# A change to a kernel

A Trainium2 kernel in raw Bass. Each change is traced through the code before it is run; then its result is given, and at the end why.

## The inputs

From the reference program:

~~~python
kernel_name = 'mk_gnn_ffn_d2_gnn_r8_b38b88'
~~~

The reference program's inputs, by name, type and shape:

~~~text
x: float32 [6250, 256]
src: int32 [206250]
dst: int32 [206250]
L0_gnn_Wq: float32 [256, 256]
L0_gnn_bq: float32 [256]
L0_gnn_Wk: float32 [256, 256]
L0_gnn_bk: float32 [256]
L0_gnn_Wv: float32 [256, 256]
L0_gnn_bv: float32 [256]
L0_gnn_Wo: float32 [256, 256]
L0_gnn_bo: float32 [256]
L0_ffn_gamma: float32 [256]
L0_ffn_beta: float32 [256]
L0_ffn_Wr: float32 [256, 8]
L0_ffn_br: float32 [8]
L0_ffn_W1: float32 [8, 256, 512]
L0_ffn_b1: float32 [8, 512]
L0_ffn_W2: float32 [8, 512, 256]
L0_ffn_b2: float32 [8, 256]
L1_gnn_w1: float32 [256, 128]
L1_gnn_b1: float32 [128]
L1_gnn_w2: float32 [128, 256]
L1_gnn_b2: float32 [256]
L1_gnn_gcn_w: float32 [256, 1]
L1_gnn_gcn_b: float32 [1]
L1_ffn_W1: float32 [256, 1024]
L1_ffn_b1: float32 [1024]
L1_ffn_Wg: float32 [1024, 8]
L1_ffn_bg: float32 [8]
L1_ffn_Wd: float32 [8, 1024, 256]
L1_ffn_bd: float32 [8, 256]
~~~

## The kernel

This version passes the check below. Parts that the changes do not touch are left out, as marked.

~~~python
from contextlib import ExitStack
import concourse.bass as bass
from concourse import mybir
F32 = mybir.dt.float32
BF16 = mybir.dt.bfloat16
I32 = mybir.dt.int32
I16 = mybir.dt.int16
ALU = mybir.AluOpType
ACT = mybir.ActivationFunctionType
AX = mybir.AxisListType
P = 128
N = 6250
D = 256
DC = D // P
HEADS, HD = 8, 32
E = 206250
NB = 50
FULL = N // P
TAIL = N - FULL * P
ET = -(-E // P)
ETAIL = E - (ET - 1) * P
CH = 16
CI = 104
NI = CH * CI
# ... lines 25 to 37 stand in the diff
        self.keep = ExitStack()
        self.taken = []
    def sem(self, name):
        self.taken.append(self.nc.alloc_semaphore(name=name))
        return self.taken[-1]
# ... lines 43 to 47 left out
def chained(engine, sem, start=0):
    count = [start]
    def link(instruction):
        count[0] += 1
        instruction.then_inc(sem, 1)
        engine.wait_ge(sem, count[0])
    return link
# ... lines 55 to 69 left out
def layernorm_stats(nc, st, name, x, stats, mean, rstd, tmp, inner=None):
    inner_done = st.sem(f"{name}_inner_done")
    stat_done = st.sem(f"{name}_stat_done")
    chain = st.sem(f"{name}_chain")
# ... lines 74 to 102 left out
        def _(act):
            act.wait_ge(var_ready, 1)
            nc.scalar.activation(tmp[:], rstd[:], ACT.Sqrt).then_inc(root_ready, 1)
def load_x(nc, st, name, x_dram, x):
    zeroed = st.sem(f"{name}_zeroed")
    loaded = st.sem(f"{name}_loaded")
    with nc.Block() as block:
        @block.vector
        def _(dve):
            nc.vector.memset(x[:, FULL:NB, :], 0.0).then_inc(zeroed, 1)
        @block.sync
        def _(sp):
            sp.dma_start(x[:, 0:FULL, :], x_dram[0:FULL * P, :].rearrange("(b p) d -> p b d", p=P)).then_inc(loaded, 16)
            sp.wait_ge(zeroed, 1)
            sp.dma_start(x[0:TAIL, FULL, :], x_dram[FULL * P:N, :]).then_inc(loaded, 16)
            sp.wait_ge(loaded, 32)
def project_qkv(nc, st, x, mean, rstd, ident, ones, weights, biases, q_all, kv_dram):
    with ExitStack() as ctx:
# ... lines 121 to 125 left out
        pt = ctx.enter_context(nc.psum_tensor("qkv_pt", [P, 2, 512], F32))
        pq = ctx.enter_context(nc.psum_tensor("qkv_pq", [P, 2, 512], F32))
# ... lines 128 to 135 left out
        stored = [st.sem(f"qkv_stored{k}") for k in range(2)]
        with nc.Block() as block:
# ... lines 138 to 185 left out
            def _(act):
                with act.Fori(0, NB // 2) as h:
                    b = h * 2
                    for k in range(2):
                        act.wait_ge(xt_psum, b + k + 1)
                        act.wait_ge(products, b)
                        nc.scalar.copy(xt[:, k, :], pt[:, k, 0:D]).then_inc(xt_ready, 1)
# ... lines 193 to 211 stand in the diff
        behind = sb("behind", [P, NB])
        many = sb("many", [P, FULL + 1])
# ... lines 214 to 220 left out
        table = sb("table", [P, IG, FULL + 1])
        got_row = sb("got_row", [P, IG, P], I32)
        got_col = sb("got_col", [P, IG, P], I32)
        rowf = sb("rowf", [P, IG, P])
        key = sb("key", [P, IG, P], I16)
# ... lines 226 to 234 stand in the diff
        counts_done = st.sem("it_counts_done")
        summed = st.sem("it_summed")
# ... lines 237 to 241 left out
        stored = st.sem("it_stored")
        NBLK = FULL + 1
# ... lines 244 to 269 stand in the diff
                        nc.gpsimd.indirect_dma_start(got[:, g, :], None, scratch[name],
                                                     bass.IndirectOffsetOnAxis(ap=tile_int[:, g:g + 1], axis=0)).then_inc(gathered, 16)
# ... lines 272 to 278 stand in the diff
                        pe.wait_ge(turned_out, n - 1)
                    of = rowf if n % 2 == 0 else colf
                    nc.tensor.transpose(turned[:, n % 2, 0:P], of[:, n // 2, :], ident[:]).then_inc(turned_ready, 1)
            @block.vector
# ... lines 283 to 295 stand in the diff
                link(nc.vector.tensor_scalar(behind[:], total[:, 0:NB], float(P - 1), None, ALU.add))
# ... lines 297 to 308 left out
                wide = [P, IG, NBLK]
# ... lines 310 to 330 left out
                for n in range(2 * IG):
# ... lines 332 to 343 stand in the diff
        kg = sb("kg", [P, RING, QUAD, D])
        index = sb("index", [P, RING, QUAD], I32)
# ... lines 346 to 351 stand in the diff
        index_ready = st.sem("sc_index_ready")
        hot_ready = st.sem("sc_hot_ready")
        hot_turned = st.sem("sc_hot_turned")
        hot_t_ready = st.sem("sc_hot_t_ready")
# ... lines 356 to 361 stand in the diff
            def _(pool):
                nc.gpsimd.memset(col[:, NI:NI + QUAD], 0).then_inc(index_ready, 1)
                nc.gpsimd.tensor_copy(index[:, 0, :], col[:, 0:QUAD]).then_inc(index_ready, 1)
                with pool.Fori(0, QUADS // RING) as s:
                    for u in range(RING):
# ... lines 367 to 369 left out
                        nc.gpsimd.tensor_copy(index[:, (u + 1) % RING, :],
                                              col[:, bass.ds((q + 1) * QUAD, QUAD)]).then_inc(index_ready, 1)
# ... lines 372 to 376 left out
            def _(pe):
                def turn(u):
# ... lines 379 to 384 stand in the diff
                    for u in range(2):
                        q = s * 2 + u
                        blk = load_blocks(nc, item_block, q, mybir.EngineType.PE)
                        pe.wait_ge(hot_t_ready, q + 1)
                        for half in range(2):
                            pe.wait_ge(product_ready, q * 2 + half + 1)
# ... lines 391 to 394 left out
                            last.then_inc(q_expanded, 1)
# ... lines 396 to 401 stand in the diff
                    nc.scalar.copy(hot_t[:, u, :, :].rearrange("p j n -> p (j n)"), pt[:, u, 0:QUAD * P]).then_inc(hot_t_ready, 1)
# ... lines 403 to 411 left out
            def _(dve):
                def one_hots(q, u):
                    for j in range(QUAD):
                        last = nc.vector.tensor_scalar(hot[:, u, j, :], iota_free[:], rel[:, bass.ds(q * QUAD + j, 1)], None, ALU.is_equal)
# ... lines 416 to 427 stand in the diff
                            for j in (2 * half, 2 * half + 1):
                                dve.wait_ge(gathered[v * QUAD + j], s * 16 + 16)
                            dve.wait_ge(reduced, q * 2 + half + 1)
                            nc.vector.tensor_tensor(product[:, pair, :].rearrange("p j d -> p (j d)"),
                                                    kg[:, v, pair, :].rearrange("p j d -> p (j d)"),
                                                    pq[:, u, half, :], ALU.mult).then_inc(product_ready, 1)
                            dve.wait_ge(product_ready, q * 2 + half + 5)
                            nc.vector.tensor_reduce(
# ... lines 436 to 441 stand in the diff
    keys_flat = keys.rearrange("i e -> (i e)")
    GROUPS = CI // QUAD
    with ExitStack() as ctx:
        def sb(name, shape, dt=F32):
            return ctx.enter_context(nc.sbuf_tensor(f"sm_{name}", shape, dt))
# ... lines 447 to 459 left out
        turned = ctx.enter_context(nc.psum_tensor("sm_turned", [P, 2, 512], F32))
# ... lines 461 to 464 left out
        chain = st.sem("sm_chain")
# ... lines 466 to 559 left out
def aggregate(nc, st, probs, v_dram, rel, col, item_block, iota_free, acc):
    with ExitStack() as ctx:
        def sb(name, shape, dt=F32):
            return ctx.enter_context(nc.sbuf_tensor(f"ag_{name}", shape, dt))
# ... lines 564 to 566 left out
        weighted = sb("weighted", [P, 2, QUAD, AW])
        sums = ctx.enter_context(nc.psum_tensor("ag_sums", [P, 2, QUAD, 512], F32))
# ... lines 569 to 572 left out
        weighted_ready = st.sem("ag_weighted_ready")
        summed = st.sem("ag_summed")
        added = st.sem("ag_added")
        QUADS = NI // QUAD
        with nc.Block() as block:
# ... lines 578 to 593 left out
            def _(act):
                with act.Fori(0, QUADS // 2) as s:
                    for u in range(2):
                        q = s * 2 + u
                        act.wait_ge(added, q * 4)
                        nc.scalar.copy(weighted[:, u, :, D:D + HEADS], probs[:, bass.ds(q * QUAD, QUAD), :]).then_inc(p_ready, 1)
# ... lines 600 to 613 left out
            def _(dve):
                def weigh(q, v, s):
# ... lines 616 to 619 left out
                    for half in range(2):
                        pair = slice(2 * half, 2 * half + 2)
                        for j in (2 * half, 2 * half + 1):
                            dve.wait_ge(gathered[v * QUAD + j], s * 16 + 16)
                        nc.vector.tensor_tensor(
# ... lines 625 to 627 left out
                            ALU.mult).then_inc(weighted_ready, 1)
                def add(q, v):
                    u = v % 2
                    blk = load_blocks(nc, item_block, q, mybir.EngineType.DVE)
                    for j in range(QUAD):
                        dve.wait_ge(summed, q * 2 + j // 2 + 1)
                        dve.wait_ge(added, q * 4 + j + 4)
# ... lines 635 to 641 stand in the diff
                        q = s * RING + v
# ... lines 643 to 649 left out
def attention_output(nc, st, acc, x, wo, bo, ident, ones):
    with ExitStack() as ctx:
# ... lines 652 to 654 left out
        rows = ctx.enter_context(nc.sbuf_tensor("ao_rows", [P, 2, D], F32))
        turned = ctx.enter_context(nc.sbuf_tensor("ao_turned", [P, 2, D], F32))
        pt = ctx.enter_context(nc.psum_tensor("ao_pt", [P, 2, 512], F32))
        po = ctx.enter_context(nc.psum_tensor("ao_po", [P, 2, 512], F32))
        w_loaded = st.sem("ao_w_loaded")
        chain = st.sem("ao_chain")
# ... lines 661 to 667 left out
            def _(sp):
                sp.dma_start(w[:], wo.rearrange("(c p) n -> p c n", p=P)).then_inc(w_loaded, 16)
                sp.dma_start(bias[:], bo.rearrange("(a n) -> a n", a=1)).then_inc(w_loaded, 16)
# ... lines 671 to 689 left out
            def _(act):
                with act.Fori(0, NB // 2) as h:
                    b = h * 2
                    for k in range(2):
                        act.wait_ge(po_ready, b)
                        act.wait_ge(pt_ready, b + k + 1)
                        nc.scalar.copy(turned[:, k, :], pt[:, k, 0:D]).then_inc(turned_ready, 1)
# ... lines 697 to 713 left out
def turn(nc, st, name, x, affine, xt, ident, scale=None, shift=None):
    with ExitStack() as ctx:
        rows = ctx.enter_context(nc.sbuf_tensor(f"{name}_rows", [P, 2, D], F32))
        pt = ctx.enter_context(nc.psum_tensor(f"{name}_pt", [P, 2, 512], F32))
# ... lines 718 to 767 left out
        def sb(name, shape, dt=F32):
            return ctx.enter_context(nc.sbuf_tensor(f"ro_{name}", shape, dt))
# ... lines 770 to 777 left out
        pt = ctx.enter_context(nc.psum_tensor("ro_pt", [P, 2, 512], F32))
        loaded = st.sem("ro_loaded")
        product = st.sem("ro_product")
# ... lines 781 to 783 left out
        chain = st.sem("ro_chain")
# ... lines 785 to 789 left out
            def _(sp):
                sp.dma_start(w[:], wr.rearrange("(c p) e -> p c e", p=P)).then_inc(loaded, 16)
                sp.dma_start(bias[:], br.rearrange("(e a) -> e a", a=1)).then_inc(loaded, 16)
# ... lines 793 to 856 left out
        def sb(what, shape, dt=F32):
            return ctx.enter_context(nc.sbuf_tensor(f"{name}_{what}", shape, dt))
# ... lines 859 to 861 left out
        both = sb("both", [P, NB, EX])
# ... lines 863 to 865 left out
        count = sb("count", [P, EX])
# ... lines 867 to 872 left out
        table = sb("table", [1, listed, EX])
# ... lines 874 to 876 left out
        chain = st.sem(f"{name}_chain")
        masks_ready = st.sem(f"{name}_masks_ready")
        summed = st.sem(f"{name}_summed")
        with nc.Block() as block:
            @block.gpsimd
            def _(pool):
                nc.gpsimd.iota(node[:], pattern=[[P, NB]], base=0, channel_multiplier=1,
                               allow_small_or_imprecise_dtypes=True).then_inc(made, 1)
                nc.gpsimd.iota(tile_no[:], pattern=[[1, listed]], base=0, channel_multiplier=0,
                               allow_small_or_imprecise_dtypes=True).then_inc(made, 1)
            @block.tensor
            def _(pe):
                pe.wait_ge(masks_ready, 1)
                flat = both[:].rearrange("p b e -> p (b e)")
                nc.tensor.matmul(ps[:, 0, 0:NB * EX], ones[:], flat, start=True, stop=True)
                nc.tensor.matmul(ps[:, 1, 0:NB * EX], before[:], flat, start=True, stop=True).then_inc(summed, 1)
# ... lines 893 to 937 left out
        zero = ctx.enter_context(nc.sbuf_tensor(f"{name}_zero", [P, D], F32))
        made = st.sem(f"{name}_made")
        stored = st.sem(f"{name}_stored")
        with nc.Block() as block:
            @block.vector
            def _(dve):
                nc.vector.memset(zero[:], 0.0).then_inc(made, 1)
            @block.sync
            def _(sp):
                sp.wait_ge(made, 1)
                sp.dma_start(rows_dram.rearrange("(t p) d -> p t d", p=P),
                             zero[:].unsqueeze(1).to_broadcast([P, blocks, D])).then_inc(stored, 16)
                sp.wait_ge(stored, 16)
def scatter_rows(nc, st, name, x, affine, scatter, rows_dram):
    picks = len(scatter)
    steps = len(affine)
    RS = 7
    assert NX % RS == 0
    with ExitStack() as ctx:
        rows = ctx.enter_context(nc.sbuf_tensor(f"{name}_rows", [P, RS, D], F32))
# ... lines 958 to 1009 left out
def gather_rows(nc, st, name, y_dram, gather, shares, x):
    picks = len(gather)
    RD = 6
# ... lines 1013 to 1015 left out
        rows = ctx.enter_context(nc.sbuf_tensor(f"{name}_rows", [P, RD, picks, D], F32))
# ... lines 1017 to 1069 left out
def mixture_tiles(nc, st, rows_dram, y_dram, expert_of, w1, b1, w2, b2, gamma, beta, ident):
    H = w1.shape[2]
    HC = H // P
    with ExitStack() as ctx:
        def sb(name, shape, dt=F32):
            return ctx.enter_context(nc.sbuf_tensor(f"mx_{name}", shape, dt))
# ... lines 1076 to 1079 left out
        rows = sb("rows", [P, 4, D])
        xt = sb("xt", [P, 2, D])
        raw = sb("raw", [P, 2, H])
# ... lines 1083 to 1087 left out
        pt = ctx.enter_context(nc.psum_tensor("mx_pt", [P, 2, 512], F32))
        py = ctx.enter_context(nc.psum_tensor("mx_py", [P, 2, 512], F32))
        loaded = st.sem("mx_loaded")
# ... lines 1091 to 1257 left out
def load_experts(nc, expert_of, tile, engine, many=1):
    _, values = nc.values_load_multi_w_load_instructions(
        expert_of[0:1, bass.ds(tile, many)], engines=[engine], min_val=0, max_val=EX - 1,
        skip_runtime_bounds_check_because="slots caps the experts' numbers at EX - 1")
    return values
def gate_and_values(nc, st, xt, w1, b1, w2, b2, gcn_w, h_dram, ident, gate, h):
    R = w1.shape[1]
    assert R == P
    with ExitStack() as ctx:
        def sb(name, shape, dt=F32):
            return ctx.enter_context(nc.sbuf_tensor(f"ga_{name}", shape, dt))
        w1_sb, w2_sb, gw = sb("w1", [P, DC, R]), sb("w2", [R, D]), sb("gw", [P, DC])
        b1_sb, b2_sb = sb("b1", [P, 1]), sb("b2", [P, DC])
        total = sb("total", [P, DC])
# ... lines 1272 to 1277 left out
        loaded = st.sem("ga_loaded")
        product = st.sem("ga_product")
# ... lines 1280 to 1282 left out
        chain = st.sem("ga_chain")
# ... lines 1284 to 1346 left out
def graph_values(nc, st, h, degree, dis, g, g_dram, ident):
    with ExitStack() as ctx:
        g_rows = ctx.enter_context(nc.sbuf_tensor("gv_rows", [NB, P], F32))
        root = ctx.enter_context(nc.sbuf_tensor("gv_root", [P, NB], F32))
        pt = ctx.enter_context(nc.psum_tensor("gv_pt", [P, 512], F32))
        chain = st.sem("gv_chain")
# ... lines 1353 to 1355 left out
        turned = st.sem("gv_turned")
        rows_ready = st.sem("gv_rows_ready")
        stored = st.sem("gv_stored")
        with nc.Block() as block:
# ... lines 1360 to 1369 left out
            def _(act):
                act.wait_ge(more, 1)
                nc.scalar.activation(root[:], dis[:], ACT.Sqrt).then_inc(rooted, 1)
            @block.tensor
            def _(pe):
                pe.wait_ge(g_ready, 1)
                nc.tensor.transpose(pt[0:NB, 0:P], g[:], ident[:]).then_inc(turned, 1)
            @block.sync
            def _(sp):
                sp.wait_ge(rows_ready, 1)
                sp.dma_start(g_dram.rearrange("(b n) a -> b (n a)", b=NB), g_rows[:]).then_inc(stored, 16)
                sp.wait_ge(stored, 16)
# ... lines 1382 to 1452 stand in the diff
        chain = st.sem(f"{name}_chain")
        with nc.Block() as block:
            @block.vector
            def _(dve):
                link = chained(dve, chain)
                link(nc.vector.tensor_copy(whole[:], col[:, 0:NI]))
                link(nc.vector.tensor_scalar(high[:], col[:, 0:NI], 7, None, ALU.arith_shift_right))
# ... lines 1460 to 1465 stand in the diff
            return ctx.enter_context(nc.sbuf_tensor(f"gu_{name}", shape, dt))
# ... lines 1467 to 1469 left out
        rows = sb("rows", [P, 2, D])
        factor = sb("factor", [P, 2, D])
        loaded = st.sem("gu_loaded")
        chain = st.sem("gu_chain")
# ... lines 1474 to 1479 left out
            def _(sp):
                sp.dma_start(bias[:], gcn_b.rearrange("(a n) -> a n", a=1).to_broadcast([P, 1])).then_inc(loaded, 16)
# ... lines 1482 to 1511 left out
        def sb(name, shape, dt=F32):
            return ctx.enter_context(nc.sbuf_tensor(f"r1_{name}", shape, dt))
# ... lines 1514 to 1521 left out
        loaded = st.sem("r1_loaded")
# ... lines 1523 to 1527 left out
        chain = st.sem("r1_chain")
# ... lines 1529 to 1533 left out
            def _(sp):
                sp.dma_start(wg_sb[:], wg.rearrange("(c p) e -> p c e", p=P)).then_inc(loaded, 16)
                sp.dma_start(bg_sb[:], bg.rearrange("(a e) -> a e", a=1)).then_inc(loaded, 16)
# ... lines 1537 to 1600 left out
        def sb(name, shape, dt=F32):
            return ctx.enter_context(nc.sbuf_tensor(f"rt_{name}", shape, dt))
        wd_sb = sb("wd", [P, EX, HC, D])
        bd_sb = sb("bd", [P, EX, D])
        rows = sb("rows", [P, 2, 2, D])
# ... lines 1606 to 1610 left out
        py = ctx.enter_context(nc.psum_tensor("rt_py", [P, 2, 2, 512], F32))
        loaded = st.sem("rt_loaded")
        came = [st.sem(f"rt_came{u}") for u in range(2)]
        turned = st.sem("rt_turned")
# ... lines 1615 to 1686 left out
            def _(act):
                act.sem_inc(h_ready, 2)
                with act.Fori(0, STEPS) as s:
                    for hc in range(HC):
                        act.wait_ge(h_used, s * HC + hc + 1)
                        act.wait_ge(h_product, s * HC + hc + 1)
                        nc.scalar.activation(hidden[:, hc, :], ph[:, hc % 2, 0:2 * P], ACT.Gelu, bias=b1_sb[:, hc:hc + 1]).then_inc(h_ready, 1)
# ... lines 1694 to 1725 left out
        def _(sp):
            for to, of in pairs:
                sp.dma_start(to, of).then_inc(moved, 16)
            sp.wait_ge(moved, 16 * len(pairs))
def load_columns(nc, st, name, pairs):
    moved = st.sem(f"{name}_moved")
    with nc.Block() as block:
        @block.sync
        def _(sp):
            for to, of in pairs:
                sp.dma_start(to, of.rearrange("(c p) -> p c", p=P), allow_slow_non_contiguous=True).then_inc(moved, 16)
            sp.wait_ge(moved, 16 * len(pairs))
def build(nc, a, out):
    st = Stage(nc)
    keep = st.keep
# ... lines 1741 to 1747 stand in the diff
    h_dram, g_dram = dram("h_values", (NB * P, 1)), dram("g_values", (NB * P, 1))
    def sb(ctx, name, shape, dt=F32):
        return ctx.enter_context(nc.sbuf_tensor(name, shape, dt))
    ident, before = sb(keep, "ident", [P, P]), sb(keep, "before", [P, P])
    iota_free, iota_part = sb(keep, "iota_free", [P, P]), sb(keep, "iota_part", [P, 1])
    ones, order = sb(keep, "ones", [P, P]), sb(keep, "order", [P, EX])
# ... lines 1754 to 1756 left out
    degree = sb(keep, "degree", [P, NB])
    constants(nc, st, ident, before, iota_free, iota_part, ones, order)
# ... lines 1759 to 1765 stand in the diff
        with ExitStack() as queries:
            q_all = sb(queries, "q_all", [P, NB, D])
            with ExitStack() as nodes:
                x = sb(nodes, "x_first", [P, NB, D])
                load_x(nc, st, "x_first", a["x"], x)
# ... lines 1771 to 1785 stand in the diff
        x_dram = dram("x_between", (P, NB, D))
        move(nc, st, "x_out", [(x_dram, x[:])])
    st.hand_back()
    with ExitStack() as ctx:
# ... lines 1790 to 1815 left out
        with ExitStack() as gnn:
            gate = sb(gnn, "gate", [P, D])
            h, dis, g = sb(gnn, "h", [P, NB]), sb(gnn, "dis", [P, NB]), sb(gnn, "g", [P, NB])
            sums = sb(gnn, "neighbour_sums", [P, NB])
# ... lines 1820 to 1824 left out
                                a["L1_gnn_gcn_w"], h_dram, ident, gate, h)
# ... lines 1826 to 1839 stand in the diff
            hidden_channels = a["L1_ffn_W1"].shape[1]
            rows_dram, y_dram = dram("routed_rows", ((T2 + 1) * P, D)), dram("routed_y", (T2 * P, D))
# ... lines 1842 to 1876 left out
~~~

## The check

Each version is built for the chip and then run in the instruction-level simulator with its race detector on. The run must end, and the outputs must be finite and agree with the reference within bounds. A version can fail by a data race, a semaphore race, a deadlock, NaN or inf, wrong values, a read of memory that it has not written, or a refusal by the build. The simulator fills memory that was never written with NaN and refuses most reads of bytes that still belong to an earlier tile.

## Change 1, to the kernel above

~~~diff
--- before.py
+++ after.py
@@ -25,13 +25,18 @@
 IG = NI // P
 assert NI >= ET + FULL + 1
 PAD_ROW = 8192
+RP = 125
+SL = 2048
+KEY_EXPONENT = 0x30000000
+assert P * SL >= ET * P
 BIG = 1.0e38
 CL = CI * P
 EPS = 1e-5
 EX = 8
 QUAD = 4
+GROUP = 16
 RING = 4
-AW = D + HEADS + 1
+AW = D + HEADS
 class Stage:
     def __init__(self, nc):
         self.nc = nc
@@ -193,19 +198,124 @@
                     for k in range(2):
                         act.wait_ge(products, b + k + 1)
                         nc.scalar.activation(q_all[:, bass.ds(b + k, 1), :].rearrange("p a d -> p (a d)"), pq[:, k, 0:D], ACT.Copy, scale=float(HD) ** -0.5).then_inc(q_out, 1)
-def item_tables(nc, st, row_in, col_in, scratch, ident, ones, rel, col):
-    RP = 125
+def sort_edges(nc, st, src, dst, scratch, rowf, ident, iota_part):
     RE = E // RP
-    assert RP * RE == E
+    assert RP * RE == E and N <= 1 << 13
+    CHUNKS = SL // P
+    with ExitStack() as ctx:
+        def sb(name, shape, dt=F32):
+            return ctx.enter_context(nc.sbuf_tensor(f"so_{name}", shape, dt))
+        raw = [sb("raw_src", [P, SL], I32), sb("raw_dst", [P, SL], I32)]
+        keys = [sb("keys0", [P, SL]), sb("keys1", [P, SL])]
+        part_int = sb("part_int", [P, 1], I32)
+        bits = sb("bits", [P, 8], I32)
+        sign = sb("sign", [P, 8])
+        change = sb("change", [P, 8])
+        turned = ctx.enter_context(nc.psum_tensor("so_turned", [P, SL], F32))
+        padded = st.sem("so_padded")
+        loaded = st.sem("so_loaded")
+        chain = st.sem("so_chain")
+        exchanged = st.sem("so_exchanged")
+        to_turn = st.sem("so_to_turn")
+        half_turned = st.sem("so_half_turned")
+        half_out = st.sem("so_half_out")
+        decoded = st.sem("so_decoded")
+        stored = st.sem("so_stored")
+        MERGES = 7
+        buffers = []
+        with nc.Block() as block:
+            @block.sync
+            def _(sp):
+                sp.wait_ge(padded, 2)
+                sp.dma_start(raw[0][0:RP, 0:RE], src.rearrange("(p e) -> p e", p=RP)).then_inc(loaded, 16)
+                sp.dma_start(raw[1][0:RP, 0:RE], dst.rearrange("(p e) -> p e", p=RP)).then_inc(loaded, 16)
+                sp.wait_ge(decoded, 1)
+                for of, name in zip(raw, ("rows", "cols")):
+                    sp.dma_start(scratch[name].rearrange("t e -> (t e)").rearrange("(p f) -> p f", p=P), of[:]).then_inc(stored, 16)
+                sp.wait_ge(stored, 32)
+            @block.vector
+            def _(dve):
+                link = chained(dve, chain)
+                nc.vector.memset(raw[0][:], PAD_ROW - 1).then_inc(padded, 1)
+                nc.vector.memset(raw[1][:], 0).then_inc(padded, 1)
+                link(nc.vector.tensor_copy(part_int[:], iota_part[:]))
+                link(nc.vector.memset(bits[:], 0))
+                for n in range(MERGES):
+                    link(nc.vector.tensor_scalar(bits[:, n:n + 1], part_int[:], n, 1, ALU.arith_shift_right, ALU.bitwise_and))
+                link(nc.vector.tensor_copy(sign[:], bits[:]))
+                link(nc.vector.tensor_scalar(sign[:], sign[:], -2.0, 1.0, ALU.mult, ALU.add))
+                link(nc.vector.tensor_tensor(change[:, 1:8], sign[:, 1:8], sign[:, 0:7], ALU.mult))
+                dve.wait_ge(loaded, 32)
+                link(nc.vector.tensor_scalar(raw[0][:], raw[0][:], 13, KEY_EXPONENT, ALU.logical_shift_left, ALU.bitwise_or))
+                link(nc.vector.tensor_tensor(raw[0][:], raw[0][:], raw[1][:], ALU.bitwise_or))
+                link(nc.vector.tensor_scalar(keys[0][:], raw[0][:].bitcast(F32), sign[:, 0:1], None, ALU.mult))
+                state = {"at": 0, "done": 0, "turns": 0}
+                def exchange(half, mirrored=False):
+                    if state["done"]:
+                        dve.wait_ge(exchanged, state["done"])
+                    of, to = (k[:].rearrange("p (n two h) -> p n two h", two=2, h=half)
+                              for k in (keys[state["at"]], keys[1 - state["at"]]))
+                    high = slice(None, None, -1) if mirrored else slice(None)
+                    pair = of[:, :, 0, :], of[:, :, 1, high]
+                    nc.vector.tensor_tensor(to[:, :, 0, :], *pair, ALU.min).then_inc(exchanged, 1)
+                    nc.vector.tensor_tensor(to[:, :, 1, high], *pair, ALU.max).then_inc(exchanged, 1)
+                    state["done"] += 2
+                    state["at"] = 1 - state["at"]
+                def turn_keys():
+                    dve.sem_inc(to_turn, 1)
+                    state["turns"] += 1
+                    dve.wait_ge(half_turned, 2 * state["turns"] - 1)
+                    to = keys[1 - state["at"]]
+                    nc.vector.tensor_copy(to[:, 0:SL // 2], turned[:, 0:SL // 2]).then_inc(half_out, 1)
+                    dve.wait_ge(half_out, 2 * state["turns"])
+                    buffers.append(state["at"])
+                    state["at"] = 1 - state["at"]
+                half = 1
+                while half < SL:
+                    exchange(half, mirrored=True)
+                    finer = half // 2
+                    while finer:
+                        exchange(finer)
+                        finer //= 2
+                    half *= 2
+                for n in range(1, MERGES + 1):
+                    dve.wait_ge(exchanged, state["done"])
+                    link(nc.vector.tensor_scalar(keys[1 - state["at"]][:], keys[state["at"]][:], change[:, n:n + 1], None, ALU.mult))
+                    state["at"] = 1 - state["at"]
+                    turn_keys()
+                    for m in range(n - 1, -1, -1):
+                        exchange(1 << m)
+                    dve.wait_ge(exchanged, state["done"])
+                    turn_keys()
+                    half = SL // 2
+                    while half:
+                        exchange(half)
+                        half //= 2
+                dve.wait_ge(exchanged, state["done"])
+                final = keys[state["at"]][:].bitcast(I32)
+                link(nc.vector.tensor_scalar(raw[0][:], final, 13, (1 << 13) - 1, ALU.arith_shift_right, ALU.bitwise_and))
+                link(nc.vector.tensor_copy(rowf[:], raw[0][:]))
+                nc.vector.tensor_scalar(raw[1][:], final, (1 << 13) - 1, None, ALU.bitwise_and).then_inc(decoded, 1)
+            @block.tensor
+            def _(pe):
+                for n, at in enumerate(buffers):
+                    pe.wait_ge(to_turn, n + 1)
+                    for c in range(CHUNKS):
+                        last = nc.tensor.transpose(turned[:, c * P:(c + 1) * P], keys[at][:, c * P:(c + 1) * P], ident[:])
+                        if c % (CHUNKS // 2) == CHUNKS // 2 - 1:
+                            last.then_inc(half_turned, 1)
+            @block.scalar
+            def _(act):
+                for n, at in enumerate(buffers):
+                    act.wait_ge(half_turned, 2 * n + 2)
+                    nc.scalar.copy(keys[1 - at][:, SL // 2:SL], turned[:, SL // 2:SL]).then_inc(half_out, 1)
+def item_tables(nc, st, rows, scratch, ident, ones, rel, col):
     with ExitStack() as ctx:
         def sb(name, shape, dt=F32):
             return ctx.enter_context(nc.sbuf_tensor(f"it_{name}", shape, dt))
-        raw = sb("raw", [RP, RE], I32)
-        rows = sb("rows", [RP, RE])
-        below = sb("below", [RP, RE])
+        below = sb("below", [P, 2, SL])
         bound = sb("bound", [P, NB])
         count = sb("count", [P, NB])
-        padding = sb("padding", [1, 2 * P], I32)
         ptr = sb("ptr", [P, NB], I32)
         up = sb("up", [P, NB], I32)
         first = sb("first", [P, NB])
@@ -226,9 +336,6 @@
         colf = sb("colf", [P, IG, P])
         total = ctx.enter_context(nc.psum_tensor("it_total", [P, 512], F32))
         turned = ctx.enter_context(nc.psum_tensor("it_turned", [P, 2, 512], F32))
-        loaded = st.sem("it_loaded")
-        pad_made = st.sem("it_pad_made")
-        padded = st.sem("it_padded")
         made = st.sem("it_made")
         counted = st.sem("it_counted")
         chain = st.sem("it_chain")
@@ -244,26 +351,16 @@
         with nc.Block() as block:
             @block.sync
             def _(sp):
-                sp.dma_start(raw[:], row_in.rearrange("(p e) -> p e", p=RP)).then_inc(loaded, 16)
-                for n, (src, dst) in enumerate(((row_in, scratch["rows"]), (col_in, scratch["cols"]))):
-                    flat = dst.rearrange("t e -> (t e)")
-                    sp.dma_start(flat[0:E].rearrange("(a e) -> a e", a=50), src.rearrange("(a e) -> a e", a=50)).then_inc(padded, 16)
-                    if n == 0:
-                        sp.wait_ge(pad_made, 2)
-                    sp.dma_start(dst[ET - 1:ET, ETAIL:P], padding[0:1, n * P + ETAIL:(n + 1) * P]).then_inc(padded, 16)
                 sp.wait_ge(tables_ready, 1)
                 sp.dma_start(scratch["item_block"].rearrange("(g p) -> p g", p=P), block_int[:], allow_slow_non_contiguous=True).then_inc(stored, 16)
                 sp.dma_start(scratch["keys"].rearrange("(g p) e -> p g e", p=P), key[:]).then_inc(stored, 16)
                 sp.wait_ge(stored, 32)
             @block.gpsimd
             def _(pool):
-                nc.gpsimd.memset(padding[0:1, 0:P], PAD_ROW - 1).then_inc(pad_made, 1)
-                nc.gpsimd.memset(padding[0:1, P:2 * P], 0).then_inc(pad_made, 1)
                 nc.gpsimd.iota(bound[:], pattern=[[P, NB]], base=0, channel_multiplier=0,
                                allow_small_or_imprecise_dtypes=True).then_inc(made, 1)
                 nc.gpsimd.iota(item[:], pattern=[[P, IG]], base=0, channel_multiplier=1,
                                allow_small_or_imprecise_dtypes=True).then_inc(made, 1)
-                pool.wait_ge(padded, 64)
                 pool.wait_ge(tiles_ready, 1)
                 for g in range(IG):
                     for got, name in ((got_row, "rows"), (got_col, "cols")):
@@ -272,7 +369,7 @@
             @block.tensor
             def _(pe):
                 pe.wait_ge(counts_done, 1)
-                nc.tensor.matmul(total[:, 0:NB], ones[0:RP, :], count[0:RP, :], start=True, stop=True).then_inc(summed, 1)
+                nc.tensor.matmul(total[:, 0:NB], ones[:], count[:], start=True, stop=True).then_inc(summed, 1)
                 pe.wait_ge(tables_ready, 1)
                 for n in range(2 * IG):
                     if n >= 2:
@@ -283,13 +380,16 @@
             def _(dve):
                 link = chained(dve, chain)
                 dve.wait_ge(made, 2)
-                dve.wait_ge(loaded, 16)
-                link(nc.vector.tensor_copy(rows[:], raw[:]))
-                with dve.Fori(0, NB) as b:
-                    nc.vector.tensor_scalar(below[:], rows[:], bound[0:RP, bass.ds(b, 1)], None, ALU.is_lt).then_inc(counted, 1)
-                    dve.wait_ge(counted, 2 * b + 1)
-                    nc.vector.tensor_reduce(count[0:RP, bass.ds(b, 1)], below[:], AX.X, ALU.add).then_inc(counted, 1)
-                    dve.wait_ge(counted, 2 * b + 2)
+                for k in range(2):
+                    nc.vector.tensor_scalar(below[:, k, :], rows[:], bound[:, k:k + 1], None, ALU.is_lt,
+                                            ALU.add, accum_out=count[:, k:k + 1]).then_inc(counted, 1)
+                with dve.Fori(1, NB // 2) as h:
+                    for k in range(2):
+                        b = h * 2 + k
+                        dve.wait_ge(counted, b - 1)
+                        nc.vector.tensor_scalar(below[:, k, :], rows[:], bound[:, bass.ds(b, 1)], None, ALU.is_lt,
+                                                ALU.add, accum_out=count[:, bass.ds(b, 1)]).then_inc(counted, 1)
+                dve.wait_ge(counted, NB)
                 nc.vector.memset(many[:], 0.0).then_inc(counts_done, 1)
                 dve.wait_ge(summed, 1)
                 link(nc.vector.tensor_copy(ptr[:], total[:, 0:NB]))
@@ -332,12 +432,12 @@
                     dve.wait_ge(turned_ready, n + 1)
                     to = rel if n % 2 == 0 else col
                     nc.vector.tensor_copy(to[:, (n // 2) * P:(n // 2 + 1) * P], turned[:, n % 2, 0:P]).then_inc(turned_out, 1)
-def load_blocks(nc, item_block, q, engine):
+def load_blocks(nc, item_block, q, engine, many=QUAD):
     _, values = nc.values_load_multi_w_load_instructions(
-        item_block[0:1, bass.ds(q * QUAD, QUAD)], engines=[engine], min_val=0, max_val=NB - 1,
+        item_block[0:1, bass.ds(q * many, many)], engines=[engine], min_val=0, max_val=NB - 1,
         skip_runtime_bounds_check_because="item_tables counts at most FULL + 1 block ends before an item")
     return values
-def edge_scores(nc, st, q_all, k_dram, rel, col, item_block, iota_free, ident, scores):
+def edge_scores(nc, st, q_all, k_dram, rel, col, col_lo, col_hi, item_block, iota_free, ident, scores, degree):
     with ExitStack() as ctx:
         def sb(name, shape, dt=F32):
             return ctx.enter_context(nc.sbuf_tensor(f"sc_{name}", shape, dt))
@@ -346,6 +446,11 @@
         hot = sb("hot", [P, 2, QUAD, P])
         hot_t = sb("hot_t", [P, 2, QUAD, P])
         product = sb("product", [P, QUAD, D])
+        low = sb("low", [P, 2, QUAD, P], BF16)
+        high = sb("high", [P, 2, QUAD, NB], BF16)
+        zero = sb("zero", [P, P], BF16)
+        degree_rows = sb("degree_rows", [NB, P])
+        table = ctx.enter_context(nc.psum_tensor("sc_table", [P, 512], F32))
         pt = ctx.enter_context(nc.psum_tensor("sc_pt", [P, 2, 512], F32))
         pq = ctx.enter_context(nc.psum_tensor("sc_pq", [P, 2, 2, 512], F32))
         gathered = [st.sem(f"sc_gathered{k}") for k in range(RING * QUAD)]
@@ -356,6 +461,10 @@
         q_expanded = st.sem("sc_q_expanded")
         product_ready = st.sem("sc_product_ready")
         reduced = st.sem("sc_reduced")
+        zeroed = st.sem("sc_zeroed")
+        column_hot = st.sem("sc_column_hot")
+        column_counted = st.sem("sc_column_counted")
+        degree_out = st.sem("sc_degree_out")
         QUADS = NI // QUAD
         with nc.Block() as block:
             @block.gpsimd
@@ -379,6 +488,9 @@
                     for j in range(QUAD):
                         last = nc.tensor.transpose(pt[:, u, j * P:(j + 1) * P], hot[:, u, j, :], ident[:])
                     last.then_inc(hot_turned, 1)
+                pe.sem_inc(column_counted, 2)
+                pe.wait_ge(zeroed, 1)
+                nc.tensor.matmul(table[0:NB, 0:P], zero[:, 0:NB], zero[:], start=True, stop=False)
                 pe.wait_ge(hot_ready, 1)
                 turn(0)
                 with pe.Fori(0, QUADS // 2) as s:
@@ -396,6 +508,13 @@
                             if half == 0:
                                 pe.wait_ge(hot_ready, q + 2)
                                 turn(1 - u)
+                        pe.wait_ge(column_hot, q * 2 + 2)
+                        for j in range(QUAD):
+                            last = nc.tensor.matmul(table[0:NB, 0:P], high[:, u, j, :], low[:, u, j, :], start=False, stop=False)
+                        last.then_inc(column_counted, 1)
+                nc.tensor.matmul(table[0:NB, 0:P], zero[:, 0:NB], zero[:], start=False, stop=True).then_inc(column_counted, 1)
+                pe.wait_ge(degree_out, 1)
+                nc.tensor.transpose(pq[:, 0, 0, 0:NB], degree_rows[:], ident[0:NB, 0:NB]).then_inc(column_counted, 1)
             @block.scalar
             def _(act):
                 def copy_turned(u):
@@ -416,12 +535,19 @@
                     last.then_inc(hot_ready, 1)
                 nc.vector.memset(rel[:, NI:NI + QUAD], float(P)).then_inc(product_ready, 4)
                 nc.vector.memset(product[:], 0.0).then_inc(reduced, 2)
+                nc.vector.memset(zero[:], 0.0).then_inc(zeroed, 1)
                 one_hots(0, 0)
                 with dve.Fori(0, QUADS // RING) as s:
                     for v in range(RING):
                         q, u = s * RING + v, v % 2
                         dve.wait_ge(hot_turned, q)
                         one_hots(q + 1, 1 - u)
+                        at = bass.ds(q * QUAD, QUAD)
+                        dve.wait_ge(column_counted, q + 1)
+                        for to, of in ((high, col_hi), (low, col_lo)):
+                            shape = [P, QUAD, to.shape[3]]
+                            nc.vector.tensor_tensor(to[:, u, :, :], iota_free[:, 0:shape[2]].unsqueeze(1).to_broadcast(shape),
+                                                    of[:, at].unsqueeze(2).to_broadcast(shape), ALU.is_equal).then_inc(column_hot, 1)
                         for half in range(2):
                             pair = slice(2 * half, 2 * half + 2)
                             dve.wait_ge(q_expanded, q * 2 + half + 1)
@@ -436,6 +562,10 @@
                                 scores[:, bass.ds(q * QUAD + 2 * half, 2), :].rearrange("p j h -> p (j h)"),
                                 product[:, pair, :].rearrange("p j (h d) -> p (j h) d", h=HEADS),
                                 AX.X, ALU.add).then_inc(reduced, 1)
+                dve.wait_ge(column_counted, QUADS + 3)
+                nc.vector.tensor_copy(degree_rows[:], table[0:NB, 0:P]).then_inc(degree_out, 1)
+                dve.wait_ge(column_counted, QUADS + 4)
+                nc.vector.tensor_copy(degree[:], pq[:, 0, 0, 0:NB]).then_inc(degree_out, 1)
 def softmax_over_rows(nc, st, scores, keys, bounce, ident):
     view = scores[:].rearrange("p (c g) h -> p g c h", c=CH)
     largest = scores[:].rearrange("p i h -> p (i h)")
@@ -635,7 +765,7 @@
                         to = acc[:, bass.ds(blk[j], 1), :].rearrange("p a d -> p (a d)")
                         nc.vector.tensor_tensor(to, to, sums[:, u, j, 0:AW], ALU.add).then_inc(added, 1)
                 nc.vector.memset(acc[:], 0.0).then_inc(added, 4)
-                nc.vector.memset(weighted[:, :, :, AW - 1], 1.0).then_inc(weighted_ready, 4)
+                dve.sem_inc(weighted_ready, 4)
                 weigh(0, 0, 0)
                 with dve.Fori(0, QUADS // RING - 1) as s:
                     for v in range(RING):
@@ -1382,71 +1512,80 @@
 def value_of_rows(nc, st, g_dram, rel, item_block, iota_free, weight):
     with ExitStack() as ctx:
         spread = ctx.enter_context(nc.sbuf_tensor("vr_spread", [P, NB * P], F32))
-        product = ctx.enter_context(nc.sbuf_tensor("vr_product", [P, 2 * QUAD, P], F32))
+        product = ctx.enter_context(nc.sbuf_tensor("vr_product", [P, GROUP, P], F32))
         loaded = st.sem("vr_loaded")
         done = st.sem("vr_done")
-        QUADS = NI // QUAD
         with nc.Block() as block:
             @block.sync
             def _(sp):
                 sp.dma_start(spread[:], g_dram.rearrange("n a -> (n a)").unsqueeze(0).to_broadcast([P, NB * P])).then_inc(loaded, 16)
             @block.vector
             def _(dve):
-                nc.vector.memset(product[:], 0.0).then_inc(done, 2 * QUAD)
+                nc.vector.memset(product[:], 0.0).then_inc(done, GROUP)
                 dve.wait_ge(loaded, 16)
-                with dve.Fori(0, QUADS // 2) as s:
-                    for u in range(2):
-                        q = s * 2 + u
-                        blk = load_blocks(nc, item_block, q, mybir.EngineType.DVE)
-                        dve.wait_ge(done, q * QUAD + QUAD)
-                        for j in range(QUAD):
-                            nc.vector.scalar_tensor_tensor(
-                                out=product[:, u * QUAD + j, :], in0=iota_free[:], scalar=rel[:, bass.ds(q * QUAD + j, 1)],
-                                in1=spread[:, bass.ds(blk[j] * P, P)], op0=ALU.is_equal, op1=ALU.mult,
-                                accum_out=weight[:, bass.ds(q * QUAD + j, 1)]).then_inc(done, 1)
-                dve.wait_ge(done, NI + 2 * QUAD)
-def scatter_to_columns(nc, st, name, weight, col_lo, col_hi, iota_free, sums):
+                with dve.Fori(0, NI // GROUP) as s:
+                    blk = load_blocks(nc, item_block, s, mybir.EngineType.DVE, many=GROUP)
+                    for j in range(GROUP):
+                        i = s * GROUP + j
+                        if j % (GROUP // 2) == 0:
+                            dve.wait_ge(done, i + GROUP // 2)
+                        nc.vector.scalar_tensor_tensor(
+                            out=product[:, j, :], in0=iota_free[:], scalar=rel[:, bass.ds(i, 1)],
+                            in1=spread[:, bass.ds(blk[j] * P, P)], op0=ALU.is_equal, op1=ALU.mult,
+                            accum_out=weight[:, bass.ds(i, 1)]).then_inc(done, 1)
+                dve.wait_ge(done, NI + GROUP)
+def scatter_to_columns(nc, st, name, weight, col_lo, col_hi, iota_free, ident, sums):
     with ExitStack() as ctx:
         def sb(what, shape, dt=F32):
             return ctx.enter_context(nc.sbuf_tensor(f"{name}_{what}", shape, dt))
-        low = sb("low", [P, 2, QUAD, P])
-        high = sb("high", [P, 2, QUAD, NB])
+        low = sb("low", [P, 2, GROUP, P])
+        high = sb("high", [P, 2, GROUP, NB])
         zero = sb("zero", [P, P])
+        rows = sb("rows", [NB, P])
         table = ctx.enter_context(nc.psum_tensor(f"{name}_table", [P, 512], F32))
+        turned = ctx.enter_context(nc.psum_tensor(f"{name}_turned", [P, 512], F32))
         zeroed = st.sem(f"{name}_zeroed")
+        chosen = st.sem(f"{name}_chosen")
         ready = st.sem(f"{name}_ready")
         used = st.sem(f"{name}_used")
         out = st.sem(f"{name}_out")
-        QUADS = NI // QUAD
+        GROUPS = NI // GROUP
         with nc.Block() as block:
             @block.tensor
             def _(pe):
                 pe.sem_inc(used, 2)
                 pe.wait_ge(zeroed, 1)
-                nc.tensor.matmul(table[:, 0:NB], zero[:], zero[:, 0:NB], start=True, stop=False)
-                with pe.Fori(0, QUADS // 2) as s:
+                nc.tensor.matmul(table[0:NB, 0:P], zero[:, 0:NB], zero[:], start=True, stop=False)
+                with pe.Fori(0, GROUPS // 2) as s:
                     for u in range(2):
-                        pe.wait_ge(ready, s * 2 + u + 1)
-                        for j in range(QUAD):
-                            last = nc.tensor.matmul(table[:, 0:NB], low[:, u, j, :], high[:, u, j, :], start=False, stop=False)
+                        pe.wait_ge(ready, s * 4 + 2 * u + 2)
+                        for j in range(GROUP):
+                            last = nc.tensor.matmul(table[0:NB, 0:P], high[:, u, j, :], low[:, u, j, :], start=False, stop=False)
                         last.then_inc(used, 1)
-                nc.tensor.matmul(table[:, 0:NB], zero[:], zero[:, 0:NB], start=False, stop=True).then_inc(used, 1)
+                nc.tensor.matmul(table[0:NB, 0:P], zero[:, 0:NB], zero[:], start=False, stop=True).then_inc(used, 1)
+                pe.wait_ge(out, 1)
+                nc.tensor.transpose(turned[:, 0:NB], rows[:], ident[0:NB, 0:NB]).then_inc(used, 1)
             @block.vector
             def _(dve):
                 nc.vector.memset(zero[:], 0.0).then_inc(zeroed, 1)
-                with dve.Fori(0, QUADS // 2) as s:
+                with dve.Fori(0, GROUPS // 2) as s:
                     for u in range(2):
                         q = s * 2 + u
+                        at = bass.ds(q * GROUP, GROUP)
+                        wide, narrow = [P, GROUP, P], [P, GROUP, NB]
                         dve.wait_ge(used, q + 1)
-                        for j in range(QUAD):
-                            at = bass.ds(q * QUAD + j, 1)
-                            nc.vector.tensor_scalar(low[:, u, j, :], iota_free[:], col_lo[:, at], None, ALU.is_equal)
-                            last = nc.vector.tensor_scalar(high[:, u, j, :], iota_free[:, 0:NB], col_hi[:, at], weight[:, at],
-                                                           ALU.is_equal, ALU.mult)
-                        last.then_inc(ready, 1)
-                dve.wait_ge(used, QUADS + 3)
-                nc.vector.tensor_copy(sums[:], table[:, 0:NB]).then_inc(out, 1)
-def split_columns(nc, st, name, col, col_lo, col_hi):
+                        nc.vector.tensor_tensor(high[:, u, :, :], iota_free[:, 0:NB].unsqueeze(1).to_broadcast(narrow),
+                                                col_hi[:, at].unsqueeze(2).to_broadcast(narrow), ALU.is_equal).then_inc(chosen, 1)
+                        nc.vector.tensor_tensor(low[:, u, :, :], iota_free[:].unsqueeze(1).to_broadcast(wide),
+                                                col_lo[:, at].unsqueeze(2).to_broadcast(wide), ALU.is_equal).then_inc(ready, 1)
+                        dve.wait_ge(chosen, q + 1)
+                        nc.vector.tensor_tensor(high[:, u, :, :], high[:, u, :, :],
+                                                weight[:, at].unsqueeze(2).to_broadcast(narrow), ALU.mult).then_inc(ready, 1)
+                dve.wait_ge(used, GROUPS + 3)
+                nc.vector.tensor_copy(rows[:], table[0:NB, 0:P]).then_inc(out, 1)
+                dve.wait_ge(used, GROUPS + 4)
+                nc.vector.tensor_copy(sums[:], turned[:, 0:NB]).then_inc(out, 1)
+def split_columns(nc, st, name, rel, col, col_lo, col_hi):
     with ExitStack() as ctx:
         whole = ctx.enter_context(nc.sbuf_tensor(f"{name}_whole", [P, NI], F32))
         high = ctx.enter_context(nc.sbuf_tensor(f"{name}_high", [P, NI], I32))
@@ -1460,6 +1599,10 @@
                 link(nc.vector.tensor_copy(col_hi[:], high[:]))
                 link(nc.vector.scalar_tensor_tensor(out=col_lo[:], in0=col_hi[:], scalar=-float(P), in1=whole[:],
                                                     op0=ALU.mult, op1=ALU.add))
+                link(nc.vector.tensor_scalar(whole[:], rel[:, 0:NI], 0.0, float(P), ALU.is_lt, ALU.mult))
+                link(nc.vector.tensor_tensor(col_hi[:], col_hi[:], whole[:], ALU.add))
+                link(nc.vector.tensor_scalar(whole[:], rel[:, 0:NI], float(P), float(P), ALU.is_ge, ALU.mult))
+                link(nc.vector.tensor_tensor(col_hi[:], col_hi[:], whole[:], ALU.add))
 def gated_update(nc, st, x, mean, rstd, dis, g, sums, gcn_b, gate):
     with ExitStack() as ctx:
         def sb(name, shape, dt=F32):
@@ -1741,7 +1884,7 @@
     def dram(name, shape, dt=F32):
         return nc.dram_tensor(name, shape, dt, kind="Internal").ap()
     k_dram, v_dram = dram("k_table", (NB * P, D)), dram("v_table", (NB * P, D))
-    scratch = {"rows": dram("edge_rows", (ET, P), I32), "cols": dram("edge_cols", (ET, P), I32),
+    scratch = {"rows": dram("edge_rows", (SL, P), I32), "cols": dram("edge_cols", (SL, P), I32),
                "item_block": dram("item_block", (NI,), I32), "keys": dram("item_keys", (NI, P), I16)}
     rel_dram, col_dram = dram("item_rel", (P, NI)), dram("item_col", (P, NI), I32)
     bounce = [dram(f"bounce{n}", (P, 1)) for n in range(2)]
@@ -1759,7 +1902,10 @@
     with ExitStack() as ctx:
         rel, col = sb(ctx, "rel", [P, NI + QUAD]), sb(ctx, "col", [P, NI + QUAD], I32)
         item_block = sb(ctx, "item_block_sb", [1, NI], I32)
-        item_tables(nc, st, a["dst"], a["src"], scratch, ident, ones, rel, col)
+        with ExitStack() as edges:
+            rows = sb(edges, "sorted_rows", [P, SL])
+            sort_edges(nc, st, a["src"], a["dst"], scratch, rows, ident, iota_part)
+            item_tables(nc, st, rows, scratch, ident, ones, rel, col)
         move(nc, st, "items", [(item_block[:], scratch["item_block"].rearrange("(a i) -> a i", a=1)),
                                (rel_dram, rel[:, 0:NI]), (col_dram, col[:, 0:NI])])
         scores = sb(ctx, "scores", [P, NI, HEADS])
@@ -1771,15 +1917,12 @@
                 layernorm_stats(nc, st, "ln_attention", x, stats, mean, rstd, tmp)
                 project_qkv(nc, st, x, mean, rstd, ident, ones, [a[f"L0_gnn_W{n}"] for n in "qkv"],
                             [a[f"L0_gnn_b{n}"] for n in "qkv"], q_all, (k_dram, v_dram))
-            edge_scores(nc, st, q_all, k_dram, rel, col, item_block, iota_free, ident, scores)
+            col_lo, col_hi = sb(queries, "col_lo", [P, NI]), sb(queries, "col_hi", [P, NI])
+            split_columns(nc, st, "split", rel, col, col_lo, col_hi)
+            edge_scores(nc, st, q_all, k_dram, rel, col, col_lo, col_hi, item_block, iota_free, ident, scores, degree)
         softmax_over_rows(nc, st, scores, scratch["keys"], bounce, ident)
         acc = sb(ctx, "acc", [P, NB, AW])
         aggregate(nc, st, scores, v_dram, rel, col, item_block, iota_free, acc)
-        copied = st.sem("degree_copied")
-        with nc.Block() as block:
-            @block.vector
-            def _(dve):
-                nc.vector.tensor_copy(degree[:], acc[:, :, AW - 1]).then_inc(copied, 1)
         x = sb(ctx, "x_second", [P, NB, D])
         load_x(nc, st, "x_second", a["x"], x)
         attention_output(nc, st, acc, x, a["L0_gnn_Wo"], a["L0_gnn_bo"], ident, ones)
@@ -1826,14 +1969,14 @@
             graph_values(nc, st, h, degree, dis, g, g_dram, ident)
             with ExitStack() as edges:
                 rel, col = sb(edges, "rel_again", [P, NI]), sb(edges, "col_again", [P, NI], I32)
-                col_lo, col_hi = sb(edges, "col_lo", [P, NI]), sb(edges, "col_hi", [P, NI])
+                col_lo, col_hi = sb(edges, "col_lo_again", [P, NI]), sb(edges, "col_hi_again", [P, NI])
                 weight = sb(edges, "weight", [P, NI])
                 item_block = sb(edges, "item_block_again", [1, NI], I32)
                 move(nc, st, "items_again", [(item_block[:], scratch["item_block"].rearrange("(a i) -> a i", a=1)),
                                              (rel[:], rel_dram), (col[:], col_dram)])
-                split_columns(nc, st, "split", col, col_lo, col_hi)
+                split_columns(nc, st, "split_again", rel, col, col_lo, col_hi)
                 value_of_rows(nc, st, g_dram, rel, item_block, iota_free, weight)
-                scatter_to_columns(nc, st, "neighbours", weight, col_lo, col_hi, iota_free, sums)
+                scatter_to_columns(nc, st, "neighbours", weight, col_lo, col_hi, iota_free, ident, sums)
             gated_update(nc, st, x, mean, rstd, dis, g, sums, a["L1_gnn_gcn_b"], gate)
         st.hand_back()
         with ExitStack() as ffn:
~~~

### Trace

1. Hunks in order:
 - Constants RP, SL=2048, KEY_EXPONENT and GROUP=16; AW falls from 265 to 264.
 - New `sort_edges`: raw and keys pairs [P,2048], PSUM `turned` of 4 banks, nine semaphores.
 - `item_tables` takes `rows`, loses its loads, padding and `padded`, and counts with `accum_out`.
 - `load_blocks` gains `many`.
 - `edge_scores` gains bf16 `low`, `high` and `zero`, a `table` bank, and column_hot, column_counted, degree_out.
 - `aggregate` swaps a memset for `sem_inc`.
 - `value_of_rows` and `scatter_to_columns` go to groups of 16; `split_columns` masks.
 - `build` sorts first, counts degree by column, and renames the second col_lo/col_hi.

2. Key encoding. `raw[0]` is shifted by 13 and ORed with 0x30000000, then `raw[1]` is ORed in. Rows are below 8192, so they fill bits 13 to 25 and columns bits 0 to 12; bits 28 and 29 give exponent 96 to 103. Every key is a finite normal float whose order equals integer order. Bitwise operations and shifts pass raw bits on VectorE, as the Trainium skill's page on DVE scalar operands states. Multiplying by ±1 is exact.

3. Unloaded bytes. The DMA fills [0:125, 0:1650]; 125*1650 = 206250 = E. The rest comes from `memset(raw[0][:], PAD_ROW - 1)` and the zero memset. SP waits `padded, 2`, and VectorE waits `loaded, 32` before reading. Pads have row 8191 and sort last; nothing is read unwritten.

4. Row sort. half=1..1024 uses the mirrored exchange, then finer ones. Each writes the other buffer in two disjoint halves; the next waits `exchanged, state["done"]`, so both source reads and both writes are over. 66 exchanges give count 132.

5. Merges. `sign[:,0]` orders rows alternately. For n=1, `change` makes the factor sign1, pairs are bitonic, and the transposed exchange at distance 1 followed by 1024..1 finishes the merge. For n=4, distances are 8,4,2,1 inside each 128-column chunk, then within the row. For n=7, `bits[:,7]` is 0, so the sign is +1 and the final keys are positive. Decoding `>>13 & 8191` leaves 0x18000 & 0x1FFF = 0 from the exponent. The sort is right.

6. Turns. Could PE overwrite PSUM still being read? VectorE reads banks 0-1 after `half_turned` 2t-1 while PE fills banks 2-3; ScalarE reads those after 2n+2. The next `to_turn` follows `wait_ge(half_out, 2 * turns)`, which needs both copies. Before each `sem_inc(to_turn, 1)` either `link` or the `exchanged` wait has drained VectorE, so the keys have landed and the target buffer is idle. 14 turns; half_out ends at 28.

7. `buffers` is filled by the vector body, and the tensor and scalar bodies stand after it in the text. If bodies run as decorated, PE and ScalarE see 14 entries. How the decorator runs its body is not printed; the placement fits immediate execution.

8. Output of the sort: `decoded` comes from the last VectorE instruction, after chained waits on `raw[0]` and `rowf`. SP stores 2048*128 words to each (SL,P) scratch and waits 32. This takes over the removed `padded, 64` wait, being a completion wait before the item block starts; the pool's gathers still wait `tiles_ready`.

9. Counting. Slots 0 and 1 are used by b=0,1. At b=2 the wait is 1, so b=0 is over; at b=49 it is 48, so b=47 is over. `wait_ge(counted, NB)` covers all 50. Pads at 8191 exceed the last bound. The ones matmul now spans 128 written partitions. Reading `ALU.add` with no second scalar as the accumulation operator is the builder's affair; the Trainium skill does not say.

10. Roles. Old rows were `a["dst"]` and columns `a["src"]`; now `raw[0]` is `src`. Is this a wrong swap? Attention moves to rows of src, and neighbour sums from sums[src] += g[dst] to sums[dst] += g[src]. Degree stays per dst, because it is now counted over columns. The old kernel paired a dst degree with sums at src and attention over dst, which a reference would match naturally on a graph holding both directions of each edge; there the swap is neutral. The new pairing is the conventional one. The reference body is not printed, so some risk stays.

11. Degree count. Does an edge tile listed for two blocks count twice? `split_columns` adds 128 to `col_hi` where rel < 0 or rel >= 128, so iota 0..49 never matches. Pads have rel at least 8191-6272 = 1919, masked too. All steps are chained.

12. edge_scores slots. `column_counted` starts at 2. VectorE at q waits q+1, which is quad q-2 counted. For q=0 the 2 suffices; q=2 needs 3, from quad 0; q=415 needs 416, from 413. PE waits `column_hot` 2q+2, which VectorE raises before its `q_expanded` wait. PE at q does not need q's products, so no cycle forms. The end: 2+416+1 = 419 = QUADS+3, then 420.

13. PSUM in edge_scores: 1+2+4 = 7 banks. `table` has one opening `start=True`; later matmuls have no start and nothing else shares the bank, so the has_written rule of the Trainium skill's PSUM page holds. The transpose into `pq[:,0,0]` follows degree_out 1, by which time VectorE has waited out every product read. `table[0:50, 0:128]` turned gives [128,50], matching `degree`. One-hots of 0 and 1 are exact in bf16.

14. SBUF at that point: scores 52 KiB, q_all 50, rel/col 13, item_block 6.5, col_lo/hi 13, kg 16, the rest about 20. About 170 KiB is below 208.

15. aggregate. `weighted` is D+HEADS wide and both parts are written by the product and the ScalarE copy; no ones column is left. `sem_inc(weighted_ready, 4)` keeps the count base. Its waits are in left-out lines. The old reader of column AW-1 in `build` is removed.

16. value_of_rows. Slot j at i needs i-16 over. At i=0 the wait is 8, met only by the memset's 16; at i=16 it is 24, items 0..7 over; at i=1656 it is 1664. The final 1680 matches NI+GROUP. Sixteen block registers live at once on VectorE is more than before; the Trainium skill gives no register count.

17. scatter_to_columns. `used` q+1 frees the slot of q-2; `chosen` q+1 orders the in-place product; `ready` 2q+2 matches `s * 4 + 2 * u + 2`. The end: 2+104+1 = 107, then 108. Two banks, and operands [P,50] and [P,128] give [50,128].

18. No fault follows. The riskiest new access is ScalarE's write of `keys[1 - at]` beside VectorE's exchanges; `dve.wait_ge(half_out, 2 * state["turns"])` with the preceding `exchanged` wait closes it. Remaining doubts are the src/dst swap and the builder's view of `accum_out` and of 16 registers. The forecast is a pass.

Verdict before the run: it passes the check (chance of passing: 80 in 100).

### Result

The version passed the check.

## Why change 1 passed

A near version failed with a data race:

~~~text
PsumBankConflict: PSUM bank conflict (core 0): PE WRITE(sc_pt) and the earlier Activation READ(sc_pt) both use PSUM bank 1, partitions 0-31, and nothing orders them: the earlier instruction is Activation instruction #532 and engine PE is only synchronized with Activation instructions through #531.
Prior Instruction I-1929 : ACT TensorCopy wait:S[sc_hot_turned]>=R[Activation_tmp_1926] out=[dt.float32@sc_hot_t_set:[[1024, 128], [1, 512]]] in=[dt.float32@sc_pt_set:[[1024, 128], [1, 512]]]  update:S[sc_hot_t_ready]++1
[cut]
~~~

From that version to this one:

~~~diff
--- before.py
+++ after.py
@@ -515,5 +515,5 @@
                 nc.tensor.matmul(table[0:NB, 0:P], zero[:, 0:NB], zero[:], start=False, stop=True).then_inc(column_counted, 1)
                 pe.wait_ge(degree_out, 1)
-                nc.tensor.transpose(pt[:, 0, 0:NB], degree_rows[:], ident[0:NB, 0:NB]).then_inc(column_counted, 1)
+                nc.tensor.transpose(pq[:, 0, 0, 0:NB], degree_rows[:], ident[0:NB, 0:NB]).then_inc(column_counted, 1)
             @block.scalar
             def _(act):
@@ -566,5 +566,5 @@
                 nc.vector.tensor_copy(degree_rows[:], table[0:NB, 0:P]).then_inc(degree_out, 1)
                 dve.wait_ge(column_counted, QUADS + 4)
-                nc.vector.tensor_copy(degree[:], pt[:, 0, 0:NB]).then_inc(degree_out, 1)
+                nc.vector.tensor_copy(degree[:], pq[:, 0, 0, 0:NB]).then_inc(degree_out, 1)
 def softmax_over_rows(nc, st, scores, keys, bounce, ident):
     view = scores[:].rearrange("p (c g) h -> p g c h", c=CH)
~~~

The place most easily broken is the last PE write in `edge_scores`, the transpose of `degree_rows` into a bank that already has another reader. It uses `pq[:, 0, 0, 0:NB]`, whose readers are VectorE's products. Before every reduce VectorE runs `dve.wait_ge(product_ready, q * 2 + half + 5)`. The last value is 830+1+5 = 836, which is 4 from the memset plus all 832 products. VectorE then raises `degree_out`, and PE's `pe.wait_ge(degree_out, 1)` comes before the transpose. PE's own waits on `product_ready` stop at 832; `degree_out` also covers quad 414's reads.

The near version wrote `pt[:, 0, 0:NB]`, which ScalarE reads. `turn(0)` plus 416 calls of `turn(1 - u)` make 417 turns, the last into slot 0. PE waits `hot_t_ready` only up to 416, and `degree_out` orders VectorE alone. The message fits: Activation #532 reads `sc_pt` in bank 1, while PE is synchronized only through #531. That read is likely the 417th copy, as ScalarE's loop is left out.

The deciding rule comes from the message, and the Trainium skill's PSUM page agrees: two engines' accesses to one bank and quadrant must be ordered.

On a chip. No chip run of this version is shown, and a pass in the simulator leaves that open.

The trace in hindsight. Step 13 decided it: "VectorE has waited out every product read" before degree_out 1, and that holds (the wait reaches 836, the memset's 4 plus 832 products). The recounts agree: 132, 28, 419/420, 1664/1680 and 107/108. Step 18 put the greatest risk on `keys[1 - at]`, while the near version failed at the access that step 13 closes. Step 7 rested on a guess about when decorated bodies run, and step 15 on left-out waits; step 10's "conventional" pairing was a guess without the reference. The pass settles, for this check, the src/dst swap, the builder's acceptance of `accum_out` and the sixteen block registers.

To carry over. When a tail instruction reuses a PSUM bank, list that bank's last reader, including the extra prefetched trip after the loop, and check that a wait on the writer's engine covers that reader's engine.
